# A change to a kernel

A Trainium2 kernel in Tile for eight cores. Each change is traced through the code before it is run; then its result is given, and at the end why.

## The inputs

From the reference program:

~~~python
kernel_name = 'mk_prb_d1_jaxref_r8_792660'
~~~

The reference program's inputs, by name, type and shape, before any split over the cores:

~~~text
L0_attn_resid: bfloat16 [4, 1024, 256]
L0_attn_norm_w: bfloat16 [256]
L0_attn_skip_w: bfloat16 [512, 256]
L0_attn_in_w: bfloat16 [512, 256]
L0_attn_conv_w: bfloat16 [512, 4]
L0_attn_conv_b: bfloat16 [512]
L0_attn_wd1: bfloat16 [128, 512]
L0_attn_wd2: bfloat16 [512, 128]
L0_attn_wd2_b: bfloat16 [512]
L0_attn_wB: bfloat16 [16, 512]
L0_attn_wC: bfloat16 [16, 512]
L0_attn_A_log: bfloat16 [512, 16]
L0_attn_W_D: bfloat16 [512]
L0_attn_out_w: bfloat16 [256, 512]
L0_ffn_Wr: bfloat16 [256, 8]
L0_ffn_W1: bfloat16 [8, 256, 512]
L0_ffn_V1: bfloat16 [8, 256, 512]
L0_ffn_W2: bfloat16 [8, 512, 256]
~~~

## The kernel

This version passes the check below.

~~~python
import concourse.bass as bass
import concourse.tile as tile
from concourse import mybir
from concourse.libnrt import PhysicalAddress, get_dma_mask_from_physical, logical_to_physical_core_id
F32 = mybir.dt.float32
BF16 = mybir.dt.bfloat16
U32 = mybir.dt.uint32
I32 = mybir.dt.int32
ACT = mybir.ActivationFunctionType
ALU = mybir.AluOpType
AX = mybir.AxisListType
ET = mybir.EngineType
L = 1024
D = 256
E = 512
EH = 256
N = 16
NE = 8
FF = 512
EPS = 1e-5
CHUNKS = [(0, 256), (256, 512), (768, 256)]
NCH = len(CHUNKS)
NG = 4
NB = 15
def input_shard_spec():
    return {
        "L0_attn_resid": (("core_a", "core_b"), None, None),
        "L0_attn_skip_w": ("hbm", None),
        "L0_attn_wd2": ("hbm", None),
        "L0_attn_wd2_b": ("hbm",),
        "L0_attn_A_log": ("hbm", None),
        "L0_attn_W_D": ("hbm",),
    }
def kernel(tc, ins, outs):
    from contextlib import ExitStack
    with ExitStack() as st:
        _body(tc, ins, outs, st)
def _body(tc, ins, outs, st):
    nc = tc.nc
    out = outs[0]
    x_in = ins["L0_attn_resid"]
    pid = nc.partition_id()
    j = pid % 2
    def pool(name, bufs=1):
        return st.enter_context(tc.sbuf_pool(name=name, bufs=bufs))
    def psum(name, bufs):
        return st.enter_context(tc.psum_pool(name=name, bufs=bufs))
    cp = pool("const")
    sm = pool("small", 1)
    dap = pool("dap", 10)
    hp = pool("hp", 4)
    hpp = pool("hpp", 5)
    mp = pool("moe", 3)
    slp = pool("slp", 6)
    xsp = pool("xsp", 2)
    wep = pool("wep", 4)
    cbp = pool("cbp", 5)
    dgp = pool("dgp", 10)
    dr = st.enter_context(tc.tile_pool(name="dram", bufs=1, space=bass.MemoryType.DRAM))
    ps_mm = psum("psmm", 3)
    ps_b = psum("psb", 3)
    ps_y = psum("psy", 1)
    yrecv = [cp.tile([128, 2, n // 2], BF16, name=f"yrecv{c}") for c, (t0, n) in enumerate(CHUNKS)]
    gath = [dr.tile([8, n // 2, D], BF16, name=f"gath{c}") for c, (t0, n) in enumerate(CHUNKS)]
    ident = cp.tile([128, 128], BF16, name="ident")
    zero = cp.tile([128, 512], BF16, name="zero")
    nc.vector.memset(zero[:], 0.0)
    nc.gpsimd.memset(ident[:], 1.0)
    nc.gpsimd.affine_select(out=ident[:], in_=ident[:], compare_op=ALU.is_equal, fill=0.0,
                            base=0, pattern=[[-1, 128]], channel_multiplier=1)
    cc = st.enter_context(tc.collective(
        replica_groups=[list(range(8))],
        shared_outs=[t[:] for t in yrecv] + [t[:] for t in gath],
        sems=2 * NCH))
    st.enter_context(tc.manual_schedule(engines={ET.PE, ET.Activation, ET.DVE, ET.Pool}))
    def ctile(shape, dt, name):
        return cp.tile(shape, dt, name=name)
    dma = nc.sync.dma_start
    adma = nc.scalar.dma_start
    xa = ctile([128, 8, D], BF16, "xa")
    xv = x_in[0].rearrange("(i p) d -> p i d", p=128)
    inw = ctile([128, 4, D], BF16, "inw")
    nw = ctile([128, 2], BF16, "nw")
    cw = ctile([128, 4, 4], BF16, "cw")
    alog = ctile([128, 2, N], BF16, "alog")
    cb = ctile([128, 4], BF16, "cb")
    wd1 = ctile([128, E], BF16, "wd1")
    wbc = ctile([32, E], BF16, "wbc")
    wd2 = ctile([128, 2, 128], BF16, "wd2")
    wd2b = ctile([128, 2], BF16, "wd2b")
    skw = ctile([128, 2, D], BF16, "skw")
    wD = ctile([128, 2], BF16, "wD")
    xo = ctile([128, 4, D], BF16, "xo")
    wr = ctile([128, 2, NE], BF16, "wr")
    outw = ctile([128, 2, E], BF16, "outw")
    dma(out=xa[:, 0:2, :], in_=xv[:, 0:2, :])
    adma(out=inw[:], in_=ins["L0_attn_in_w"].rearrange("(i p) d -> p i d", p=128))
    dma(out=cw[:], in_=ins["L0_attn_conv_w"].rearrange("(i p) k -> p i k", p=128))
    adma(out=alog[:], in_=ins["L0_attn_A_log"].rearrange("(i p) n -> p i n", p=128))
    dma(out=nw[:], in_=ins["L0_attn_norm_w"].rearrange("(k p) -> p k", p=128))
    dma(out=wd1[:], in_=ins["L0_attn_wd1"][:, :])
    dma(out=wbc[0:16, :], in_=ins["L0_attn_wB"][:, :])
    dma(out=wbc[16:32, :], in_=ins["L0_attn_wC"][:, :])
    dma(out=wd2[:], in_=ins["L0_attn_wd2"].rearrange("(i p) r -> p i r", p=128))
    dma(out=cb[:], in_=ins["L0_attn_conv_b"].rearrange("(i p) -> p i", p=128))
    dma(out=xa[:, 2:8, :], in_=xv[:, 2:8, :])
    dma(out=wd2b[:], in_=ins["L0_attn_wd2_b"].rearrange("(i p) -> p i", p=128))
    for c, (t0, n) in enumerate(CHUNKS):
        k = n // 256
        i0 = t0 // 256
        dma(out=xo[:, i0:i0 + k, :],
            in_=x_in[0, bass.ds(j * (n // 2) + t0, n // 2), :].rearrange("(i p) d -> p i d", p=128))
    dma(out=skw[:], in_=ins["L0_attn_skip_w"].rearrange("(i p) d -> p i d", p=128))
    dma(out=wD[:], in_=ins["L0_attn_W_D"].rearrange("(i p) -> p i", p=128))
    dma(out=wr[:], in_=ins["L0_ffn_Wr"].rearrange("(k p) e -> p k e", p=128))
    dma(out=outw[:], in_=ins["L0_attn_out_w"].rearrange("(i p) e -> p i e", p=128))
    dcw = ctile([128, 4, 4, 128], BF16, "dcw")
    def prep_dcw():
        for i in range(4):
            nc.gpsimd.affine_select(out=dcw[:, i, :, :], in_=cw[:, i, :].unsqueeze(2).to_broadcast([128, 4, 128]),
                                    compare_op=ALU.is_equal, fill=0.0, base=0, pattern=[[0, 4], [-1, 128]], channel_multiplier=1)
    irep = ctile([128, 128, NG], BF16, "irep")
    def prep_irep():
        nc.gpsimd.memset(irep[:], 1.0)
        nc.gpsimd.affine_select(out=irep[:], in_=irep[:], compare_op=ALU.is_equal, fill=0.0,
                                base=0, pattern=[[-1, 128], [0, NG]], channel_multiplier=1)
    ones = ctile([128, 128], BF16, "ones")
    nc.vector.memset(ones[:], 1.0)
    iota8 = ctile([128, 4, 8], F32, "iota8")
    thr = ctile([128, NE, 4], F32, "thr")
    iob = ctile([1, NB, NE], F32, "iob")
    tri = ctile([128, 128], BF16, "tri")
    def prep_router():
        for e in range(8):
            nc.gpsimd.memset(iota8[:, :, e:e + 1], float(e))
        for k in range(4):
            nc.gpsimd.memset(thr[:, :, k:k + 1], 128.0 * k + 0.5)
        for k in range(NB):
            nc.gpsimd.memset(iob[:, k:k + 1, :], k + 0.5)
        nc.gpsimd.memset(tri[:], 1.0)
        nc.gpsimd.affine_select(out=tri[:], in_=tri[:], compare_op=ALU.is_gt, fill=0.0,
                                base=0, pattern=[[1, 128]], channel_multiplier=-1)
    xs_d = dr.tile([NB * 128, D], BF16, name="xs_d")
    y_d = dr.tile([NB * 128, D], BF16, name="y_d")
    fill = []
    ZW = 1032
    zd = dr.tile([8, 128 * ZW], BF16, name="zd")
    def fill_zd(q):
        dma(out=zd[2 * q:2 * q + 2, :].rearrange("a f -> (a f)").rearrange("(p f) -> p f", p=128).rearrange("p (k f) -> p k f", f=344),
            in_=zero[:, 0:344].unsqueeze(1).to_broadcast([128, 6, 344]))
    def fill_xs():
        fill.append(dma(out=xs_d[:].rearrange("(b p) d -> p b d", p=128),
                        in_=zero[:, 0:D].unsqueeze(1).to_broadcast([128, NB, D])))
    xin = ctile([128, 4, 3 + L], BF16, "xin")
    nc.gpsimd.memset(xin[:, :, 0:3], 0.0)
    rot = {"k": 0, "seq": [(ps_mm, "mm")] * 3 + [(ps_y, "py1")]}
    def banks(*seq):
        rot["seq"] = list(seq)
    def bank():
        rot["k"] += 1
        return rot["seq"][rot["k"] % len(rot["seq"])]
    def mm512():
        p, tag = bank()
        return p.tile([128, 512], F32, name="mm", tag=tag)
    def mmb():
        p, tag = bank()
        return p.tile([128, 1024], BF16, name="mmb", tag=tag)
    pw = ps_y.tile([128, 512], F32, name="pw", tag="py0")
    def warm(k):
        for _ in range(k):
            nc.tensor.matmul(pw[:], lhsT=zero[:, 0:128], rhs=zero[:], start=True, stop=True)
    warm(9)
    negA = ctile([128, 2, N], F32, "negA")
    def prep_negA():
        nc.scalar.activation(negA[:], alog[:], ACT.Exp)
        nc.vector.tensor_scalar(negA[:], negA[:], -1.0, None, op0=ALU.mult)
    mva = ctile([128, 8, 2], F32, "mva")
    s12 = ctile([128, 8], F32, "s12")
    rnT = ctile([128, 2, L], BF16, "rnT")
    rn = xa
    def stats(mv, xt, i):
        stt = sm.tile([128, nc.vector.BN_STATS_DIM], F32, name=f"bnst{i % 2}")
        nc.vector.bn_stats(stt[:], xt[:, i, :])
        nc.vector.bn_aggr(mv[:, i, :], stt[:])
    def front_stats(b0, b1):
        for i in range(b0, b1):
            stats(mva, xa, i)
    mhalf = ctile([128, 8], F32, "mhalf")
    nc.gpsimd.memset(mhalf[:], -0.5)
    def rsqrt(dst, var, scale, eps):
        nc.vector.tensor_scalar(dst, var, scale, eps, op0=ALU.mult, op1=ALU.add)
        nc.gpsimd.tensor_tensor(dst, dst, mhalf[:, 0:dst.shape[1]], op=ALU.pow)
    def front_sd(b0, b1):
        rsqrt(s12[:, b0:b1], mva[:, b0:b1, 1], 1.0 + EPS, EPS * EPS)
    def front_rn(b0, b1):
        for i in range(b0, b1):
            nc.vector.tensor_scalar(rn[:, i, :], xa[:, i, :], mva[:, i, 0:1], s12[:, i:i + 1],
                                    op0=ALU.subtract, op1=ALU.mult)
    def front_ln_b(b0, b1):
        pt = mmb()
        w = (b1 - b0) * 128
        for kk in range(2):
            for i in range(b0, b1):
                o = kk * w + (i - b0) * 128
                nc.tensor.transpose(pt[:, o:o + 128], rn[:, i, kk * 128:(kk + 1) * 128], ident[:])
        src = pt[:, 0:2 * w].rearrange("p (k t) -> p k t", k=2)
        if b0 in (0, 2):
            nc.vector.tensor_copy(rnT[:, :, b0 * 128:b1 * 128], src)
        else:
            nc.scalar.copy(rnT[:, :, b0 * 128:b1 * 128], src)
    nwf = ctile([128, 2], F32, "nwf")
    cbf = ctile([128, 4], F32, "cbf")
    wd2bf = ctile([128, 2], F32, "wd2bf")
    inwT = ctile([128, 2, E], BF16, "inwT")
    skwT = ctile([128, 2, EH], BF16, "skwT")
    wd1T = ctile([128, 4, 128], BF16, "wd1T")
    wbcT = ctile([128, 4, 32], BF16, "wbcT")
    wd2T = ctile([128, EH], BF16, "wd2T")
    dwD = ctile([128, 2, 128], BF16, "dwD")
    def prep_inw():
        for kk in range(2):
            pt = mmb()
            for i in range(4):
                nc.tensor.transpose(pt[:, i * 128:(i + 1) * 128], inw[:, i, kk * 128:(kk + 1) * 128], ident[:])
            if kk == 0:
                nc.scalar.activation(inwT[:, kk, :], pt[:, 0:512], ACT.Copy, scale=nwf[:, kk:kk + 1])
            else:
                nc.vector.tensor_scalar(inwT[:, kk, :], pt[:, 0:512], nwf[:, kk:kk + 1], None, op0=ALU.mult)
    def prep_wd():
        pt = mmb()
        for i in range(4):
            nc.tensor.transpose(pt[:, i * 128:(i + 1) * 128], wd1[:, i * 128:(i + 1) * 128], ident[:])
            nc.tensor.transpose(pt[:, 512 + i * 32:512 + (i + 1) * 32], wbc[:, i * 128:(i + 1) * 128], ident[0:32, 0:32])
        nc.vector.tensor_copy(wd1T[:].rearrange("p i r -> p (i r)"), pt[:, 0:512])
        nc.vector.tensor_copy(wbcT[:].rearrange("p i r -> p (i r)"), pt[:, 512:640])
        pt = mmb()
        for i in range(2):
            nc.tensor.transpose(pt[:, i * 128:(i + 1) * 128], wd2[:, i, :], ident[:])
        nc.vector.tensor_copy(wd2T[:], pt[:, 0:256])
        nc.vector.tensor_copy(cbf[:], cb[:])
        nc.vector.tensor_copy(wd2bf[:], wd2b[:])
        nc.gpsimd.affine_select(out=dwD[:], in_=wD[:].unsqueeze(2).to_broadcast([128, 2, 128]),
                                compare_op=ALU.is_equal, fill=0.0, base=0, pattern=[[0, 2], [-1, 128]], channel_multiplier=1)
    def prep_skip():
        pt = mmb()
        for kk in range(2):
            for i in range(2):
                nc.tensor.transpose(pt[:, (2 * kk + i) * 128:(2 * kk + i + 1) * 128],
                                    skw[:, i, kk * 128:(kk + 1) * 128], ident[:])
        for kk in range(2):
            nc.scalar.activation(skwT[:, kk, :], pt[:, kk * 256:256 + kk * 256], ACT.Copy, scale=nwf[:, kk:kk + 1])
    carry = ctile([128, N, 2], F32, "carry")
    cdram = dr.tile([N, L], BF16, name="cdram")
    ctt = ctile([16, 512], BF16, "ctt")
    class Front:
        pass
    ft = {}
    def ftile(c, shape, dt, name):
        key = (name, c % 2)
        if key not in ft:
            ft[key] = pool(f"ft_{name}{c % 2}")
        return ft[key].tile(shape, dt, name=f"{name}{c % 2}")
    def front_steps(c):
        t0, n = CHUNKS[c]
        nb = n // 128
        fr = Front()
        fr.c = c
        steps = []
        evac = nc.vector.tensor_copy if c == 0 else nc.scalar.copy
        meng = nc.gpsimd if c == 2 else nc.vector
        def alloc():
            fr.xc = ftile(c, [128, 4, n], BF16, "xc")
            fr.g = ftile(c, [128, 2, n], BF16, "g")
            fr.r = ftile(c, [128, n], BF16, "r")
            fr.dl = ftile(c, [128, 2, n], F32, "dl")
            fr.ct = ctt[:, 0:n]
            fr.cbc = []
            fr.dg = []
            fr.bn = ftile(c, [128, nb, N], BF16, "bn")
            fr.u = ftile(c, [128, 2, n], BF16, "u")
            fr.uT = ftile(c, [128, nb, EH], BF16, "uT")
        def inproj(i):
            if i == 0:
                alloc()
            p = mm512()
            for kk in range(2):
                nc.tensor.matmul(p[:, 0:n], lhsT=inwT[:, kk, i * 128:(i + 1) * 128], rhs=rnT[:, kk, t0:t0 + n],
                                 start=kk == 0, stop=kk == 1)
            if c == 0 and i % 2 == 0:
                nc.vector.tensor_copy(xin[:, i, 3 + t0:3 + t0 + n], p[:, 0:n])
            else:
                nc.scalar.copy(xin[:, i, 3 + t0:3 + t0 + n], p[:, 0:n])
        def conv(i):
            p = mm512()
            for k in range(4):
                nc.tensor.matmul(p[:, 0:n], lhsT=dcw[:, i, k, :], rhs=xin[:, i, t0 + k:t0 + k + n],
                                 start=k == 0, stop=k == 3)
            nc.scalar.activation(fr.xc[:, i, :], p[:, 0:n], ACT.Silu, bias=cbf[:, i:i + 1])
        def skip(i):
            p = mm512()
            for kk in range(2):
                nc.tensor.matmul(p[:, 0:n], lhsT=skwT[:, kk, i * 128:(i + 1) * 128], rhs=rnT[:, kk, t0:t0 + n],
                                 start=kk == 0, stop=kk == 1)
            nc.scalar.activation(fr.g[:, i, :], p[:, 0:n], ACT.Silu)
        def rproj():
            p = mm512()
            for i in range(4):
                nc.tensor.matmul(p[:, 0:n], lhsT=wd1T[:, i, :], rhs=fr.xc[:, i, :], start=i == 0, stop=i == 3)
            evac(fr.r[:], p[:, 0:n])
        def cproj():
            p = mm512()
            for i in range(4):
                nc.tensor.matmul(p[0:16, 0:n], lhsT=wbcT[:, i, 16:32], rhs=fr.xc[:, i, :], start=i == 0, stop=i == 3)
            evac(fr.ct, p[0:16, 0:n])
            dma(out=cdram[:, t0:t0 + n], in_=fr.ct)
            for k in range(N // NG):
                t = cbp.tile([128, NG, n], BF16, name="cbc")
                dma(out=t[:], in_=cdram[k * NG:(k + 1) * NG, t0:t0 + n].unsqueeze(0).to_broadcast([128, NG, n]))
                fr.cbc.append(t)
        def bproj():
            fr.pbn = p = mm512()
            for b in range(nb):
                for i in range(4):
                    nc.tensor.matmul(p[:, b * 16:(b + 1) * 16], lhsT=fr.xc[:, i, b * 128:(b + 1) * 128],
                                     rhs=wbcT[:, i, 0:16], start=i == 0, stop=i == 3)
        def bevac():
            nc.vector.tensor_copy(fr.bn[:].rearrange("p b n -> p (b n)"), fr.pbn[:, 0:nb * 16])
        def delta(i):
            p = mm512()
            nc.tensor.matmul(p[:, 0:n], lhsT=wd2T[:, i * 128:(i + 1) * 128], rhs=fr.r[:], start=True, stop=True)
            nc.scalar.activation(fr.dl[:, i, :], p[:, 0:n], ACT.Softplus, bias=wd2bf[:, i:i + 1])
        def umul():
            for i in range(2):
                meng.tensor_mul(fr.u[:, i, :], fr.dl[:, i, :], fr.xc[:, bass.ds(j * 2 + i, 1), :].rearrange("p a t -> p (a t)"))
        def mkdg(k):
            if c > 0:
                if k == 0:
                    dma(out=zd[0:2 * nb, :].rearrange("q (t w) -> t q w", w=ZW)[:, :, 0:8],
                        in_=fr.bn[:].rearrange("p b (h n) -> p (b h) n", h=2))
                if k < 2:
                    ts = []
                    for b in range(nb):
                        t = dgp.tile([128, 128, 8], BF16, name="dg")
                        dma(out=t[:], in_=zd[2 * b + k, 0:128 * 1024].rearrange("(p t n) -> p t n", p=128, n=8))
                        ts.append(t)
                    fr.dg.append(ts)
                return
            t = dgp.tile([128, nb, 128, NG], BF16, name="dg")
            shp = [128, nb, 128, NG]
            nc.vector.tensor_tensor(t[:], irep[:].unsqueeze(1).to_broadcast(shp),
                                    fr.bn[:, :, k * NG:(k + 1) * NG].unsqueeze(2).to_broadcast(shp), op=ALU.mult)
            fr.dg.append(t)
        def utr():
            pt = mmb()
            for b in range(nb):
                for i in range(2):
                    nc.tensor.transpose(pt[:, b * 256 + i * 128:b * 256 + (i + 1) * 128],
                                        fr.u[:, i, b * 128:(b + 1) * 128], ident[:])
            if c == 0:
                nc.vector.tensor_copy(fr.uT[:].rearrange("p b e -> p (b e)"), pt[:, 0:nb * 256])
            else:
                nc.scalar.copy(fr.uT[:].rearrange("p b e -> p (b e)"), pt[:, 0:nb * 256])
        pre = [lambda i=i: inproj(i) for i in range(4)]
        silu = [lambda i=i: conv(i) for i in range(4)] + [lambda: skip(0), lambda: skip(1)]
        post = [rproj, lambda: delta(0), lambda: delta(1), cproj, (bproj, bevac), lambda: mkdg(0), umul, utr]
        if c == 0:
            post = [rproj, (bproj, bevac), lambda: mkdg(0), lambda: delta(0), lambda: delta(1), umul, utr, cproj]
        fr.mkdg = mkdg
        return fr, pre, silu, post
    y2s = [ctile([128, 2, 2, n // 2], BF16, f"y2_{c}") for c, (t0, n) in enumerate(CHUNKS)]
    class Scan:
        def __init__(self, fr, dve_q=()):
            self.fr = fr
            self.dve_q = dve_q
            self.das = {}
            self.next_exp = 0
            self.qs = {}
            self.pbs = {}
            self.acc_done = 0
            self.py = []
        def exps(self, upto, most=99, least=-1):
            n = CHUNKS[self.fr.c][1]
            while self.next_exp <= min(2 * upto + 1, 2 * N - 1) and (most > 0 or self.next_exp <= least):
                p, i = self.next_exp // 2, self.next_exp % 2
                if n == 512 or i == 0:
                    self.dat = dap.tile([128, 512], F32, name="da")
                da = self.dat[:] if n == 512 else self.dat[:, i * n:(i + 1) * n]
                nc.scalar.activation(da, self.fr.dl[:, i, :], ACT.Exp, scale=negA[:, i, p:p + 1])
                self.das[p, i] = da
                self.next_exp += 1
                most -= 1
        def dbx(self, k):
            if k in self.pbs or k >= 2 * N:
                return
            fr = self.fr
            n = CHUNKS[fr.c][1]
            p = k // 2
            pb = ps_b.tile([128, 512], F32, name="pb")
            for o, kk in ((0, k),) if n == 512 else ((0, 2 * p), (n, 2 * p + 1)):
                i = kk % 2
                for b in range(n // 128):
                    nc.tensor.matmul(pb[:, o + b * 128:o + (b + 1) * 128], lhsT=fr.uT[:, b, i * 128:(i + 1) * 128],
                                     rhs=fr.dg[p // NG][:, b, :, p % NG] if fr.c == 0 else fr.dg[p // 8][b][:, :, p % 8],
                                     start=True, stop=True)
                self.pbs[kk] = pb[:, o:o + n]
        def scan(self, k):
            fr = self.fr
            c = fr.c
            n = CHUNKS[c][1]
            p, i = k // 2, k % 2
            if i == 0:
                self.h = hpp.tile([128, 2, n], BF16, name="h")
            da = self.das.pop((p, i))
            nc.vector.tensor_tensor_scan(self.h[:, i, :], da, self.pbs[k],
                                         0.0 if c == 0 else carry[:, p, i:i + 1], ALU.mult, ALU.add)
            if i == 1:
                if p % NG == 1 and p // NG + 1 < N // NG:
                    fr.mkdg(p // NG + 1)
                h = self.h
                q = hp.tile([128, 2, n], BF16, name="q")
                eng = nc.vector if p in self.dve_q else nc.gpsimd
                eng.tensor_tensor(q[:], h[:], fr.cbc[p // NG][:, p % NG:p % NG + 1, :].to_broadcast([128, 2, n]), op=ALU.mult)
                if c < NCH - 1:
                    nc.gpsimd.tensor_copy(carry[:, p, :], h[:, :, n - 1])
                self.qs[p] = q
        def accum(self, upto):
            fr = self.fr
            n = CHUNKS[fr.c][1]
            xo_ = [fr.xc[:, bass.ds(j * 2 + i, 1), :].rearrange("p a t -> p (a t)") for i in range(2)]
            while self.acc_done <= min(upto, N - 1):
                p = self.acc_done
                last = p == N - 1
                if p == 0:
                    if n == 512:
                        ys = [ps_y.tile([128, 512], F32, name="py", tag=f"py{i}") for i in range(2)]
                        self.py = [y[:] for y in ys]
                        for i in range(2):
                            nc.tensor.matmul(self.py[i], lhsT=dwD[:, i, :], rhs=xo_[i], start=True, stop=False)
                    else:
                        y = ps_y.tile([128, 512], F32, name="py", tag="py0")
                        self.py = [y[:, 0:n], y[:, n:2 * n], y[:]]
                        nc.tensor.matmul(y[:], lhsT=zero[:, 0:128], rhs=zero[:], start=True, stop=False)
                        for i in range(2):
                            nc.tensor.matmul(self.py[i], lhsT=dwD[:, i, :], rhs=xo_[i], start=False, stop=False)
                q = self.qs.pop(p)
                if n == 512:
                    for i in range(2):
                        nc.tensor.matmul(self.py[i], lhsT=ident[:], rhs=q[:, i, :], start=False, stop=last)
                else:
                    nc.tensor.matmul(self.py[2], lhsT=ident[:], rhs=q[:].rearrange("p i t -> p (i t)"), start=False, stop=last)
                if last:
                    for i in range(2):
                        nc.vector.tensor_tensor(y2s[fr.c][:, :, i, :], self.py[i].rearrange("p (h t) -> p h t", h=2),
                                                fr.g[:, i, :].rearrange("p (h t) -> p h t", h=2), op=ALU.mult)
                self.acc_done += 1
    res = ctile([128, 4, D], F32, "res")
    wts = ctile([128, 2, 4], F32, "wts")
    posu = ctile([128, 4, 2], I32, "posu")
    blk = ctile([1, NB], I32, "blk")
    xn = ctile([128, 4, D], BF16, "xn")
    mvo = ctile([128, 4, 2], F32, "mvo")
    s1o = ctile([128, 4], F32, "s1o")
    onesf = ctile([128, NE], F32, "onesf")
    nc.gpsimd.memset(onesf[:], 1.0)
    def moe_ln():
        for o, k, n in ((0, 1, 1), (2, 2, 2), (6, 1, 1)):
            d = {0: 0, 2: 1, 6: 3}[o]
            nc.vector.tensor_copy(mvo[:, d:d + n, :], mva[:, bass.ds(j * k + o, n), :])
        rsqrt(s1o[:], mvo[:, :, 1], 1.0, EPS)
    xrT = inw[:].rearrange("p (k i) d -> p k (i d)", k=2)
    lg = ctile([128, 4, NE], F32, "lg")
    ex = ctile([128, 4, NE], F32, "ex")
    scattered = []
    def after(a, b):
        tc.add_manual_dep(a.ins, b.ins.name, mybir.DependencyInfo(mybir.DependencyClass.Sync, mybir.DependencyReason.DATA),
                          reason="rows written at run-time places")
    def moe_units():
        mv, s1 = mvo, s1o
        bc = [128, 4, NE]
        t_ = {k: sm.tile([128, 4, NE], F32, name=k) for k in ("lgt", "ng", "m8", "idf", "ka", "kb", "ta", "tb", "pos")}
        idx = sm.tile([128, 4, 8], U32, name="idx")
        s_ = {k: sm.tile([128, 4], F32, name=k) for k in ("a1", "b1", "mx", "sums")}
        hot = sm.tile([128, 4, NE], BF16, name="hot")
        pr = sm.tile([128, 5, NE], F32, name="pr")
        gt = sm.tile([128, NE, 4], F32, name="gt")
        nbl = sm.tile([128, NE], F32, name="nbl")
        bend = sm.tile([128, NE], F32, name="bend")
        bst = sm.tile([128, NE], F32, name="bst")
        posf = sm.tile([128, 4, 2], F32, name="posf")
        ge = sm.tile([1, NB, NE], F32, name="ge")
        blf = sm.tile([1, NB], F32, name="blf")
        pc = sm.tile([128, 5, NE], F32, name="pc")
        pp = {}
        v = nc.vector
        def tr(dst, src, eng):
            pt = mmb()
            for kk in range(2):
                for i in range(4):
                    nc.tensor.transpose(pt[:, kk * 512 + i * 128:kk * 512 + (i + 1) * 128],
                                        src[:, i, kk * 128:(kk + 1) * 128], ident[:])
            eng(dst, pt[:].rearrange("p (k t) -> p k t", k=2))
        def u_xn():
            for i in range(4):
                v.tensor_scalar(xn[:, i, :], xo[:, i, :], mv[:, i, 0:1], s1[:, i:i + 1],
                                        op0=ALU.subtract, op1=ALU.mult)
        def u_res():
            v.tensor_scalar(s_["a1"][:], s1[:], 1.0, None, op0=ALU.add)
            v.tensor_mul(s_["b1"][:], mv[:, :, 0], s1[:])
            v.tensor_scalar(s_["b1"][:], s_["b1"][:], -1.0, None, op0=ALU.mult)
        def u_res2(i):
            nc.gpsimd.tensor_scalar(res[:, i, :], xo[:, i, :], s_["a1"][:, i:i + 1], s_["b1"][:, i:i + 1],
                                    op0=ALU.mult, op1=ALU.add)
        def u_logits():
            p = mm512()
            for kk in range(2):
                nc.tensor.matmul(p[:, 32:40], lhsT=ones[:], rhs=wr[:, kk, :], start=kk == 0, stop=kk == 1)
            for i in range(4):
                for kk in range(2):
                    nc.tensor.matmul(p[:, i * 8:(i + 1) * 8], lhsT=xrT[:, kk, i * 128:(i + 1) * 128], rhs=wr[:, kk, :],
                                     start=kk == 0, stop=kk == 1)
            pp["l"] = p
        def u_logits2():
            v.tensor_copy(pc[:].rearrange("p a e -> p (a e)"), pp["l"][:, 0:40])
        def maxes():
            for i in range(4):
                v.max(t_["m8"][:, i, :], t_["ng"][:, i, :])
        def idxs():
            for i in range(4):
                v.max_index(idx[:, i, :], t_["m8"][:, i, :], t_["ng"][:, i, :])
        def onehots():
            v.tensor_tensor(t_["ka"][:], iota8[:], t_["idf"][:, :, 0:1].to_broadcast(bc), op=ALU.is_equal)
            v.tensor_tensor(t_["kb"][:], iota8[:], t_["idf"][:, :, 1:2].to_broadcast(bc), op=ALU.is_equal)
        def ranks():
            p = mm512()
            for i in range(5):
                k = min(i, 3) + (i < 4)
                for a in range(k if i < 4 else 4):
                    nc.tensor.matmul(p[:, i * 8:(i + 1) * 8], lhsT=tri[:] if a == i else ones[:], rhs=hot[:, a, :],
                                     start=a == 0, stop=a == (k if i < 4 else 4) - 1)
            pp["r"] = p
        def ranks2():
            v.tensor_copy(pr[:].rearrange("p a e -> p (a e)"), pp["r"][:, 0:40])
        def scatter(i, k):
            d = nc.gpsimd.indirect_dma_start(out=xs_d[:], out_offset=bass.IndirectOffsetOnAxis(ap=posu[:, i, k:k + 1], axis=0),
                                             in_=xn[:, i, :], in_offset=None)
            for o in scattered:
                tc.declare_no_dep(d.ins, o.ins, reason="different rows")
            after(d, fill[0])
            scattered.append(d)
        return [
            u_xn, lambda: tr(xrT, xo, nc.scalar.copy), u_logits, u_logits2,
            lambda: v.tensor_tensor(t_["lgt"][:], pc[:, 4:5, :].to_broadcast(bc), mv[:, :, 0:1].to_broadcast(bc), op=ALU.mult),
            lambda: v.tensor_sub(t_["lgt"][:], pc[:, 0:4, :], t_["lgt"][:]),
            lambda: v.tensor_tensor(lg[:], t_["lgt"][:], s1[:].unsqueeze(2).to_broadcast(bc), op=ALU.mult),
            lambda: v.reduce_max(s_["mx"][:], lg[:], axis=AX.X),
            lambda: v.tensor_sub(lg[:], lg[:], s_["mx"][:].unsqueeze(2).to_broadcast(bc)),
            lambda: nc.scalar.activation(ex[:], lg[:], ACT.Exp),
            lambda: v.tensor_scalar(t_["ng"][:], ex[:], -1.0, None, op0=ALU.mult),
            maxes, idxs,
            lambda: v.tensor_copy(t_["idf"][:], idx[:]),
            onehots,
            lambda: v.tensor_add(hot[:], t_["ka"][:], t_["kb"][:]),
            ranks, ranks2,
            lambda: v.tensor_tensor(gt[:], pr[:, 4, :].unsqueeze(2).to_broadcast([128, NE, 4]), thr[:], op=ALU.is_gt),
            lambda: v.reduce_sum(nbl[:], gt[:], axis=AX.X),
            lambda: v.tensor_tensor_scan(bend[:], onesf[:], nbl[:], 0.0, ALU.mult, ALU.add),
            lambda: v.tensor_sub(bst[:], bend[:], nbl[:]),
            lambda: v.scalar_tensor_tensor(t_["pos"][:], bst[:].unsqueeze(1).to_broadcast(bc), 128.0, pr[:, 0:4, :],
                                           op0=ALU.mult, op1=ALU.add),
            lambda: v.tensor_mul(t_["ta"][:], t_["ka"][:], t_["pos"][:]),
            lambda: v.tensor_mul(t_["tb"][:], t_["kb"][:], t_["pos"][:]),
            lambda: v.reduce_sum(posf[:, :, 0], t_["ta"][:], axis=AX.X),
            lambda: v.reduce_sum(posf[:, :, 1], t_["tb"][:], axis=AX.X),
            lambda: v.tensor_copy(posu[:], posf[:]),
            lambda: v.tensor_tensor(ge[:], iob[:], bend[0:1, :].unsqueeze(1).to_broadcast([1, NB, NE]), op=ALU.is_gt),
            lambda: v.reduce_sum(blf[:], ge[:], axis=AX.X),
            lambda: v.tensor_scalar(blk[:], blf[:], float(NE - 1), None, op0=ALU.min),
            lambda: v.tensor_mul(t_["ta"][:], t_["ka"][:], ex[:]),
            lambda: v.tensor_mul(t_["tb"][:], t_["kb"][:], ex[:]),
            lambda: v.reduce_sum(wts[:, 0, :], t_["ta"][:], axis=AX.X),
            lambda: v.reduce_sum(wts[:, 1, :], t_["tb"][:], axis=AX.X),
            lambda: v.tensor_add(s_["sums"][:], wts[:, 0, :], wts[:, 1, :]),
            lambda: v.reciprocal(s_["sums"][:], s_["sums"][:]),
            lambda: v.tensor_mul(wts[:], wts[:], s_["sums"][:].unsqueeze(1).to_broadcast([128, 2, 4])),
        ], [lambda i=i, k=k: scatter(i, k) for k in range(2) for i in range(4)], [u_res] + [lambda i=i: u_res2(i) for i in range(4)]
    xTs = {}
    yg = ctile([128, 4, 2, D], BF16, "yg")
    def gather_in(g):
        k = min(4, NB - 4 * g)
        xsb = xsp.tile([128, 4, D], BF16, name="xsb")
        def load():
            d = dma(out=xsb[:, 0:k, :], in_=xs_d[g * 512:g * 512 + k * 128, :].rearrange("(b p) d -> p b d", p=128))
            for o in scattered:
                after(d, o)
        def tr():
            pt = mmb()
            for b in range(k):
                for kk in range(2):
                    o = b * 256 + kk * 128
                    nc.tensor.transpose(pt[:, o:o + 128], xsb[:, b, kk * 128:(kk + 1) * 128], ident[:])
            xTs[g] = xsp.tile([128, 4, 2, 128], BF16, name="xT")
            nc.scalar.copy(xTs[g][:, 0:k, :, :].rearrange("p b k t -> p (b k t)"), pt[:, 0:k * 256])
        return load, tr
    class Block:
        def __init__(self, b):
            self.b = b
        def load_up(self):
            self.e = e = nc.sync.value_load(blk[0:1, self.b:self.b + 1], min_val=0, max_val=NE - 1)
            self.w1 = wep.tile([128, 2, FF], BF16, name="w1")
            dma(out=self.w1[:], in_=ins["L0_ffn_W1"][bass.ds(e, 1)].rearrange("e (k p) f -> p (e k) f", p=128))
        def load_gate(self):
            self.v1 = wep.tile([128, 2, FF], BF16, name="v1")
            dma(out=self.v1[:], in_=ins["L0_ffn_V1"][bass.ds(self.e, 1)].rearrange("e (k p) f -> p (e k) f", p=128))
        def load_down(self):
            self.w2 = wep.tile([128, 4, D], BF16, name="w2")
            dma(out=self.w2[:], in_=ins["L0_ffn_W2"][bass.ds(self.e, 1)].rearrange("e (k p) d -> p (e k) d", p=128))
        def load(self):
            self.load_up()
            self.load_gate()
            self.load_down()
        def ahead(self):
            return B[self.b + 4:self.b + 5]
        def mms(self, w):
            p = mm512()
            for f in range(4):
                for kk in range(2):
                    nc.tensor.matmul(p[:, f * 128:(f + 1) * 128], lhsT=w[:, kk, f * 128:(f + 1) * 128],
                                     rhs=xTs[self.b // 4][:, self.b % 4, kk, :], start=kk == 0, stop=kk == 1)
            return p
        def up(self):
            p = self.mms(self.w1)
            self.sl = slp.tile([128, 512], BF16, name="sl")
            nc.scalar.activation(self.sl[:], p[:], ACT.Silu)
            for n in self.ahead():
                n.load_up()
        def gate_a(self):
            self.p2 = self.mms(self.v1)
            for n in self.ahead():
                n.load_gate()
        def gate_b(self):
            self.hid = mp.tile([128, 512], BF16, name="hid")
            nc.vector.tensor_tensor(self.hid[:], self.p2[:], self.sl[:], op=ALU.mult)
        def down(self):
            b = self.b
            p = mm512()
            for f in range(4):
                nc.tensor.matmul(p[:, 0:D], lhsT=self.hid[:, f * 128:(f + 1) * 128], rhs=self.w2[:, f, :],
                                 start=f == 0, stop=f == 3)
            for n in self.ahead():
                n.load_down()
            ysb = mp.tile([128, D], BF16, name="ysb")
            nc.scalar.copy(ysb[:], p[:, 0:D])
            dma(out=y_d[b * 128:(b + 1) * 128, :], in_=ysb[:])
    def gather_out(i, k):
        nc.gpsimd.indirect_dma_start(out=yg[:, i, k, :], out_offset=None, in_=y_d[:],
                                     in_offset=bass.IndirectOffsetOnAxis(ap=posu[:, i, k:k + 1], axis=0))
    def weigh(i):
        for k in range(2):
            nc.scalar.activation(yg[:, i, k, :], yg[:, i, k, :], ACT.Copy, scale=wts[:, k, i:i + 1])
    outwT = ctile([128, 4, D], BF16, "outwT")
    def outw_prep():
        pt = mmb()
        for i in range(4):
            for dd in range(2):
                nc.tensor.transpose(pt[:, i * 256 + dd * 128:i * 256 + (dd + 1) * 128],
                                    outw[:, dd, i * 128:(i + 1) * 128], ident[:])
        nc.scalar.copy(outwT[:].rearrange("p i d -> p (i d)"), pt[:])
    fins = [ctile([128, n // 256, D], BF16, f"fin{c}") for c, (t0, n) in enumerate(CHUNKS)]
    fps = {}
    def final(c, t):
        t0, n = CHUNKS[c]
        p = mm512()
        for k in range(2):
            nc.tensor.matmul(p[:, 0:D], lhsT=ident[:], rhs=yg[:, t0 // 256 + t, k, :], start=k == 0, stop=False)
        for i in range(2):
            nc.tensor.matmul(p[:, 0:D], lhsT=y2s[c][:, bass.ds(j, 1), i, t * 128:(t + 1) * 128].rearrange("p a t -> p (a t)"),
                             rhs=outwT[:, bass.ds(j * 2 + i, 1), :].rearrange("p a d -> p (a d)"), start=False, stop=False)
        for i in range(2):
            nc.tensor.matmul(p[:, 0:D], lhsT=yrecv[c][:, i, t * 128:(t + 1) * 128],
                             rhs=outwT[:, bass.ds(j * -2 + (2 + i), 1), :].rearrange("p a d -> p (a d)"),
                             start=False, stop=i == 1)
        fps[c, t] = p
    def final2(c, t):
        nc.vector.tensor_add(fins[c][:, t, :], fps.pop((c, t))[:, 0:D], res[:, CHUNKS[c][0] // 256 + t, :])
    def finals(*cts):
        return [(lambda c=c, t=t: final(c, t), lambda c=c, t=t: final2(c, t)) for c, t in cts]
    def place(arm, r):
        base = arm.logical - arm.logical % 8
        ph = logical_to_physical_core_id(base + r, arm.node_id_4, trn_type="TRN2")
        pa = PhysicalAddress.from_phys(ph)
        return pa.pnc, arm.pa.rid, get_dma_mask_from_physical(int(arm) % 128, ph)
    def exchange_y(c):
        for arm in tc.SwitchCoreId([ET.Pool], n=256):
            me = arm.logical % 8
            pnc, rid, mask = place(arm, me ^ 1)
            cc.remote_dma(yrecv[c][:], y2s[c][:, 1 - me % 2, :, :], remote_sem=cc.sems[c], pid=pnc, routing_id=rid,
                          dma_engine_mask=mask)
    def recv_y(c):
        cc.wait_inc(cc.sems[c], 16, acquire=[yrecv[c][:]])
    def send_final(cs):
        for arm in tc.SwitchCoreId([ET.Pool, ET.SP], n=256):
            me = arm.logical % 8
            pnc, rid, mask = place(arm, 0)
            tot = sum(bin(get_dma_mask_from_physical(
                logical_to_physical_core_id(arm.logical - me + r, arm.node_id_4, trn_type="TRN2"), int(arm) % 128)).count("1")
                for r in range(8))
            for c in cs:
                cc.remote_dma(gath[c][me].rearrange("(i p) d -> p i d", p=128), fins[c][:], remote_sem=cc.sems[NCH + c], pid=pnc, routing_id=rid,
                              dma_engine_mask=mask)
            if me == 0:
                for c in cs:
                    cc.wait_inc(cc.sems[NCH + c], tot, acquire=[gath[c][:]])
                    t0, n = CHUNKS[c]
                    q = n // 128
                    dma(out=out[:, t0:t0 + n, :].rearrange("b (p q) d -> b p (q d)", q=q),
                        in_=gath[c][:].rearrange("(b r) (p q) d -> b (r p) (q d)", r=2, q=q))
    def emit(steps):
        for s in steps:
            for v in s if isinstance(s, tuple) else (s,):
                v()
    def run(sc, plan, windows, depth, cap=3, lag=3):
        at = {}
        for lo, step, units in plan:
            for k, u in enumerate(units):
                for d, v in enumerate(u if isinstance(u, tuple) else (u,)):
                    at.setdefault(min(int(lo + k * step + 1e-6) + d, 2 * N - 1), []).append(v)
        for s in range(2 * N):
            if not any(a < s < b for a, b in windows):
                sc.exps(s // 2 + depth, cap, s + 2)
            for k in range(3):
                sc.dbx(s + k)
            sc.scan(s)
            for u in at.get(s, []):
                u()
            if s % 2 == 1:
                sc.accum(s // 2 - lag)
    front_stats(0, 2)
    front_sd(0, 2)
    nc.vector.tensor_copy(nwf[:], nw[:])
    prep_dcw()
    prep_irep()
    prep_router()
    prep_negA()
    front_rn(0, 2)
    prep_inw()
    warm(8)
    front_ln_b(0, 2)
    fr0, pre, silu, post = front_steps(0)
    fr1, pre1, silu1, post1 = front_steps(1)
    mu, scat, u_res = moe_units()
    emit(pre)
    prep_wd()
    front_stats(2, 4)
    emit(silu[:4])
    emit(post)
    sc0 = Scan(fr0, (11, 13))
    sc0.exps(3)
    B = [Block(b) for b in range(NB)]
    G = [gather_in(g) for g in range(4)]
    def ups(*bs):
        return [B[b].up for b in bs]
    def gates(*bs):
        return [(B[b].gate_a, B[b].gate_b) for b in bs]
    def downs(*bs):
        return [B[b].down for b in bs]
    def loads(*bs):
        return [B[b].load for b in bs]
    sc1 = Scan(fr1, (15,))
    NP = len(mu) - 10
    run(sc0, [
        (0, 1, [lambda: (front_stats(4, 6), front_sd(2, 6)), lambda: (front_stats(6, 8), front_sd(6, 8)),
                lambda: front_rn(2, 4), lambda: (front_ln_b(2, 4), front_rn(4, 6)),
                lambda: (front_ln_b(4, 6), moe_ln(), fill_xs()), lambda: front_rn(6, 8)]),
        (6, 2, [lambda q=q: fill_zd(q) for q in range(4)]),
        (5, 1, pre1),
        (3, 1, mu[1:2]),
        (8, 1, mu[:1]),
        (8, 1, [prep_skip]),
        (5, 1, mu[2:3]),
        (6, 0.45, mu[3:NP]),
        (12, 1, silu[4:] + silu1),
        (20, 1, [post1[0], post1[4][0]]),
        (22, 0, [post1[1], post1[2]]),
        (23, 1, [post1[4][1], post1[5], post1[6], post1[7], post1[3]]),
        (18, 1.7, scat),
        (18, 0.8, mu[NP:]),
        (28, 1, loads(0, 1, 2, 3)),
        (28, 1, [lambda: sc1.exps(0), lambda: sc1.exps(1), lambda: sc1.exps(2)]),
    ], [(12, 23)], 9, 4)
    fr2, pre2, silu2, post2 = front_steps(2)
    banks((ps_mm, "mm"))
    sc2 = Scan(fr2, (2, 4, 14, 15))
    run(sc1, [
        (0, 1, [G[0][0], G[1][0]]),
        (0, 1, [lambda: front_ln_b(6, 8)] + pre2),
        (5, 1, [lambda: sc0.accum(15), lambda: exchange_y(0)]),
        (5, 0.7, silu2),
        (6, 1, [G[0][1], G[2][0]]),
        (8, 1, ups(0, 1, 2, 3)),
        (10, 1, post2[:1]),
        (11, 1, gates(0, 1, 2, 3)),
        (12, 0, post2[1:3]),
        (13, 1, [lambda: recv_y(0), post2[4][0]]),
        (13, 1, downs(0, 1, 2, 3)),
        (13, 1, [G[1][1], G[3][0]]),
        (16, 0.8, ups(4, 5, 6, 7, 8)),
        (16, 1, [G[2][1], post2[4][1], post2[6]]),
        (18, 0.8, gates(4, 5, 6, 7, 8)),
        (20, 0.8, downs(4, 5, 6, 7, 8)),
        (18, 3, u_res),
        (20, 1, [post2[7], G[3][1], post2[5], post2[3]]),
        (23, 0.8, ups(9, 10, 11, 12, 13, 14)),
        (25, 0.8, gates(9, 10, 11, 12, 13, 14)),
        (27, 0.8, downs(9, 10, 11, 12, 13, 14)),
        (28, 1, [lambda: sc2.exps(1), lambda: sc2.exps(2), lambda: sc2.exps(3), lambda: sc2.exps(4)]),
        (31, 1, [lambda: sc2.dbx(0)]),
    ], [(4, 13), (15, 20), (22, 28)], 4)
    run(sc2, [
        (3, 1, [lambda: (sc1.accum(15), banks((ps_mm, "mm"), (ps_mm, "mm"), (ps_mm, "mm"), (ps_y, "py1"))), lambda: exchange_y(1), outw_prep]),
        (3, 1, [lambda i=i, k=k: gather_out(i, k) for i in range(4) for k in range(2)]),
        (12, 1, [lambda: recv_y(1)]),
        (13, 1, [lambda i=i: weigh(i) for i in range(4)]),
        (17, 1, finals((0, 0), (1, 0), (1, 1))),
        (21, 1, [lambda: send_final([0, 1])]),
    ], [], 9, 4)
    sc2.accum(15)
    exchange_y(2)
    recv_y(2)
    final(2, 0)
    final2(2, 0)
    send_final([2])
~~~

## The check

Each version is built for the chip and then run in the instruction-level simulator with its race detector on. The run must end, and the outputs must be finite and agree with the reference within bounds. A version can fail by a data race, a semaphore race, a deadlock, NaN or inf, wrong values, a read of memory that it has not written, or a refusal by the build. The simulator fills memory that was never written with NaN and refuses most reads of bytes that still belong to an earlier tile. Tile gives a tile its slot at its first write; tiles of one tag take their slots in the order in which the code first writes them, while other ready work may be reordered; a deadlock over slots is found when the kernel is built.

## Change 1, to the kernel above

~~~diff
--- before.py
+++ after.py
@@ -48,10 +48,10 @@
     cp = pool("const")
     sm = pool("small", 1)
     dap = pool("dap", 10)
-    hp = pool("hp", 4)
+    hp = pool("hp", 6)
     hpp = pool("hpp", 5)
     mp = pool("moe", 3)
-    slp = pool("slp", 6)
+    slp = pool("slp", 5)
     xsp = pool("xsp", 2)
     wep = pool("wep", 4)
     cbp = pool("cbp", 5)
@@ -584,7 +584,7 @@
             lambda: v.tensor_mul(wts[:], wts[:], s_["sums"][:].unsqueeze(1).to_broadcast([128, 2, 4])),
         ], [lambda i=i, k=k: scatter(i, k) for k in range(2) for i in range(4)], [u_res] + [lambda i=i: u_res2(i) for i in range(4)]
     xTs = {}
-    yg = ctile([128, 4, 2, D], BF16, "yg")
+    yg = []
     def gather_in(g):
         k = min(4, NB - 4 * g)
         xsb = xsp.tile([128, 4, D], BF16, name="xsb")
@@ -652,11 +652,13 @@
             nc.scalar.copy(ysb[:], p[:, 0:D])
             dma(out=y_d[b * 128:(b + 1) * 128, :], in_=ysb[:])
     def gather_out(i, k):
-        nc.gpsimd.indirect_dma_start(out=yg[:, i, k, :], out_offset=None, in_=y_d[:],
+        if not yg:
+            yg.extend(xsp.tile([128, 4, D], BF16, name="xsb") for _ in range(2))
+        nc.gpsimd.indirect_dma_start(out=yg[k][:, i, :], out_offset=None, in_=y_d[:],
                                      in_offset=bass.IndirectOffsetOnAxis(ap=posu[:, i, k:k + 1], axis=0))
     def weigh(i):
         for k in range(2):
-            nc.scalar.activation(yg[:, i, k, :], yg[:, i, k, :], ACT.Copy, scale=wts[:, k, i:i + 1])
+            nc.scalar.activation(yg[k][:, i, :], yg[k][:, i, :], ACT.Copy, scale=wts[:, k, i:i + 1])
     outwT = ctile([128, 4, D], BF16, "outwT")
     def outw_prep():
         pt = mmb()
@@ -671,7 +673,7 @@
         t0, n = CHUNKS[c]
         p = mm512()
         for k in range(2):
-            nc.tensor.matmul(p[:, 0:D], lhsT=ident[:], rhs=yg[:, t0 // 256 + t, k, :], start=k == 0, stop=False)
+            nc.tensor.matmul(p[:, 0:D], lhsT=ident[:], rhs=yg[k][:, t0 // 256 + t, :], start=k == 0, stop=False)
         for i in range(2):
             nc.tensor.matmul(p[:, 0:D], lhsT=y2s[c][:, bass.ds(j, 1), i, t * 128:(t + 1) * 128].rearrange("p a t -> p (a t)"),
                              rhs=outwT[:, bass.ds(j * 2 + i, 1), :].rearrange("p a d -> p (a d)"), start=False, stop=False)
@@ -777,15 +779,17 @@
         (8, 1, mu[:1]),
         (8, 1, [prep_skip]),
         (5, 1, mu[2:3]),
-        (6, 0.45, mu[3:NP]),
+        (7, 0.5, mu[3:10]),
+        (11.5, 0.45, mu[10:NP]),
         (12, 1, silu[4:] + silu1),
+        (8, 2, u_res),
         (20, 1, [post1[0], post1[4][0]]),
         (22, 0, [post1[1], post1[2]]),
-        (23, 1, [post1[4][1], post1[5], post1[6], post1[7], post1[3]]),
         (18, 1.7, scat),
         (18, 0.8, mu[NP:]),
         (28, 1, loads(0, 1, 2, 3)),
-        (28, 1, [lambda: sc1.exps(0), lambda: sc1.exps(1), lambda: sc1.exps(2)]),
+        (23, 2, [lambda: sc1.exps(0), lambda: sc1.exps(1), lambda: sc1.exps(2), lambda: sc1.exps(3)]),
+        (23, 1, [post1[4][1], post1[5], post1[6], post1[7], post1[3]]),
     ], [(12, 23)], 9, 4)
     fr2, pre2, silu2, post2 = front_steps(2)
     banks((ps_mm, "mm"))
@@ -807,7 +811,6 @@
         (16, 1, [G[2][1], post2[4][1], post2[6]]),
         (18, 0.8, gates(4, 5, 6, 7, 8)),
         (20, 0.8, downs(4, 5, 6, 7, 8)),
-        (18, 3, u_res),
         (20, 1, [post2[7], G[3][1], post2[5], post2[3]]),
         (23, 0.8, ups(9, 10, 11, 12, 13, 14)),
         (25, 0.8, gates(9, 10, 11, 12, 13, 14)),
~~~

### Trace

1. Hunks in order.
   - Pools: `hp` 4→6 slots (tag `q`), `slp` 6→5 slots (tag `sl`).
   - `yg` changes from a const tile of 4 KiB per partition to an empty list.
   - `gather_out` fills it with two `xsp` tiles named `xsb`; its write becomes `yg[k][:, i, :]`.
   - `weigh` and `final` use the new indexing.
   - Plan of `run(sc0, ...)`: `mu[3:NP]` is split into `(7, 0.5, mu[3:10])` and `(11.5, 0.45, mu[10:NP])`; `u_res` comes in at `(8, 2)`; the `post1` line moves down; `sc1.exps` go to `(23, 2)` with a fourth call.
   - Plan of `run(sc1, ...)`: `(18, 3, u_res)` is removed.

2. Space. `q` is at most [128, 2, 512] BF16, 2 KiB, so +4 KiB for two more slots. `sl` is 1 KiB, so −1 KiB. `yg` gives back 4 KiB, and the `xsb` tag keeps two slots of 2 KiB. The net is −1 KiB per partition.

3. Does a sixth `sl` tile become necessary? `up` writes `sl` on ACT and `gate_b` reads it on DVE one trip after `gate_a`.
   - Ups 0–3 run at 8, 9, 10, 11, and their `gate_b` at 12–15.
   - Ups 4–8 run at 16, 16, 17, 18, 19: five tiles, all older ones read by 15.
   - Ups 9–14 run at 23, 23, 24, 25, 26, 27. Ups 9–13 take five slots, and `gate_b` of 4–8 ended at 22. Up 14 at 27 needs the slot of 9, whose `gate_b` is at 26.
   - Every needed release is earlier in program order, so five slots suffice.

4. Six `xsb` tiles now share two slots. First writes come as G[0], G[1] (sc1 trips 0, 1), G[2] (7), G[3] (14), then `yg[0]` and `yg[1]` in sc2 trips 3 and 4. `yg[0]` takes G[2]'s slot, last read by `G[2][1]` at 16; `yg[1]` takes G[3]'s, last read by `G[3][1]` at 21. All eight `gather_out` calls (trips 3–10) write every `[:, i, :]` before `weigh` at 13. Shapes match: 256 elements per row. Nothing waits backward here.

5. `hp` with six slots only relaxes the wait of `q` on `accum`. The number of live `q` tiles does not grow, so this adds no new cycle.

6. `u_res` moved to sc0 trips 8, 10, 12, 14, 16. `u_res` reads `s1` (`s1o`) and `mv` (`mvo`), written by `moe_ln` in the unit at trip 4. `u_res2(i)` reads `s_["a1"]` and `s_["b1"]`, written at 8, and `xo`, loaded by DMA. `res` is a const tile read only in `final2`. GpSimd touches SBUF only.

7. `sc1.exps(0..3)` now run at 23, 25, 27, 29. They read `fr1.dl`, written by `post1[1], post1[2]` at 22, and `negA`.
   - `dap` slots: sc0 takes one tile per p, 16 in all. With 8 exps done beforehand and a cap of 3, all 32 are issued by trip 12.
   - sc1 takes one tile per exp. The pair at 23 needs p = 6, 7 (scanned by 15); at 25, p = 8, 9 (by 19); at 27, p = 10, 11 (by 23); at 29, p = 12, 13 (by 27).
   - Ten slots are enough in emission order.

8. The `post1` line keeps lo = 23 and step 1. Its position only changes the order within a trip: at 23 `exps(0)` now precedes `bevac`. They share no operand.

9. The split of `mu`. The list counted by index: 0 `u_xn`, 1 `tr`, 2 `u_logits`, 3 `u_logits2`, 4–6 logits, 7 max, 8 sub, 9 Exp, 10 `ng`, 11 `maxes`, 12 `idxs`, 13 `idf`, 14 `onehots`, 15 `hot`, 16 `ranks`, 17 `ranks2`, 18 `gt`, 19 `nbl`, 20 `bend`, 21 `bst`, 22 `pos`, 23 `ta`, 24 `tb`, 25 and 26 `posf`, 27 `v.tensor_copy(posu[:], posf[:])`, 28 `ge`, …, 37 `wts`. The length is 38, so `NP = len(mu) - 10` is 28 and `mu[10:NP]` ends with index 27.

10. Trips for the first part: `mu[3]` at 7, after `u_logits` at 5, and `mu[9]` at int(10.0) = 10. For the second: `mu[10]` at 11, `mu[20]` at 16, `mu[24]` at 17, `mu[25]` at int(18.25) = 18, `mu[26]` at int(18.7) = 18, `mu[27]` at int(11.5 + 17·0.45) = int(19.15) = 19. In the version before, `mu[27]` fell at int(6 + 24·0.45) = int(16.8) = 16.

11. Does anything read `posu` before trip 19? `(18, 1.7, scat)` is unchanged, so `scat[0]`, which is `scatter(0, 0)`, is at trip 18. It issues `indirect_dma_start` with `ap=posu[:, i, k:k + 1]`. `scat[1]` is at int(19.7) = 19 and follows `mu[27]` there, since the `mu` line stands before the `scat` line. Only the first scatter comes too early.

12. Can some line close this?
    - `posu = ctile([128, 4, 2], I32, "posu")` has no memset and no other writer; `mu[27]` is the only one.
    - In `run`, units of trip 18 are emitted before any of trip 19.
    - Tile derives dependencies from program order, so the later copy becomes a write after this read, not its producer.
    - `manual_schedule` includes Pool and DVE, and `after(d, fill[0])` concerns only the zero fill of `xs_d`.
    - Nothing closes it. The scatter's 128 row indices come from bytes never written, and as int32 the fill pattern would also point far outside the 1920 rows of `xs_d`.

13. The other late units: `mu[28]` (`ge`) at 18 reads `bend` from 16. `mu[31]` rewrites `ta` at 20, after `mu[25]` read it at 18. `mu[30]` writes `blk` at 19, before the loads at 28. Those hold.

14. Weighing. Slots, space, the moved `u_res` and the moved exps all hold. The delayed router chain leaves the write of `posu` one trip after the first scatter that indexes with it. This is fixed by emission order, so it occurs on every schedule and every core. The expected failure is a read of never-written memory (`posu`) at the first scatter; the alternative is that the build objects to a tile read before its first write and so before it has a slot.

Verdict before the run: it reads memory that it has not written, or goes out of bounds (chance of passing: 3 in 100).

### Result

The version read memory that it had not written, or went out of bounds.

~~~text
concourse.bass_interp.WorkerFailure: Worker process crashed during simulation: 1 (exit code 1), 2 (exit code 1), 3 (exit code 1), 4 (exit code 1), 5 (exit code 1), 6 (exit code 1), 7 (exit code 1), 8 (exit code 1)
Worker 1 raised RuntimeError: Attempt to read data for sbuf tensor posu_241 (id: 55) accessed memory that's uninitialized
(The other workers' errors are in this exception's `raised`, and on stderr.)
~~~

## Trying a fix

Steps 10 to 12 already found this fault. The message's `posu_241` is the const tile `posu`: `mu[27]`, its only writer, comes at trip 19, while `(18, 1.7, scat)` issues `scatter(0, 0)` at 18. Starting `scat` at 19 supplies the missing order and keeps the router's new spacing.

~~~diff
--- before.py
+++ after.py
@@ -786,5 +786,5 @@
         (20, 1, [post1[0], post1[4][0]]),
         (22, 0, [post1[1], post1[2]]),
-        (18, 1.7, scat),
+        (19, 1.7, scat),
         (18, 0.8, mu[NP:]),
         (28, 1, loads(0, 1, 2, 3)),
~~~

At trip 19 the `mu[10:NP]` line stands before the `scat` line, so `mu[27]` writes all of `posu` before the first scatter. The eight scatters fall at 19, 20, 22, 24, 25, 27, 29 and 30, still before the `G[0][0]` load of `run(sc1, ...)`, whose `after` calls then cover all eight. No space total changes. The remaining risk is a hidden fault in the `xsb` sharing or the earlier `exps`; their slot counts hold in emission order. Chance of passing: 90 in 100.

The patched version passed the check.

The run confirms that the patched kernel passes the whole check; it was not run on a chip. The patch cures the fault: the copy into `posu` and `scatter(0, 0)` share trip 19, and the copy is emitted first. It gives up only one trip of distance, the last scatter now standing at 30 instead of 29. The change keeps all its other lines, and the printed code shows no second place to mend.

## Why change 1 failed

The rule comes from the code: `run` emits units in the order of their trip and, within a trip, in the order of the plan's lines. Tile orders accesses as traced, so a later copy cannot feed an earlier read. Before the change a margin of two trips between the two plan entries protected the read; nothing else did.

A chip would be harmed too: the first scatter would use leftover SBUF bytes as row indices, so rows of `xn` would go to arbitrary places and their own places could stay zero.

The trace in hindsight. The forecast was right. Steps 9 to 12 decided it. One detail is false: step 7 gives a cap of 3, but `[(12, 23)], 9, 4)` passes depth 9 and cap 4 to `run`; all 32 exps are still issued by trip 12, so its conclusion holds. The message settles step 14's alternative: the build accepted the tile and the simulator refused the read. The patched version keeps the two-slot `xsb` sharing, the five `sl` slots, the early `u_res` and the moved `sc1.exps`, so its pass agrees with the conclusions of steps 2 to 8. No step rested on left-out lines.

To carry over. When a plan of (start, step, units) is retimed, compute the trip of the unit that writes each result and compare it with the trip of the first unit that reads it, here `mu[27]`, which writes `posu`, against `scat[0]`. If both fall in one trip, the order of the plan's lines decides.
